# A change to a kernel

A Trainium2 kernel in raw Bass. Each change is traced through the code before it is run; then its result is given, and at the end why.

## The inputs

From the reference program:

~~~python
kernel_name = 'mk_perceiver_d1_seqx_r4_4cc269'
~~~

The reference program's inputs, by name, type and shape:

~~~text
x: float32 [8, 64, 512]
ctx_2048: float32 [8, 1601, 512]
L0_xattn_ln_w: float32 [512]
L0_xattn_ln_b: float32 [512]
L0_xattn_wq: float32 [2048, 512]
L0_xattn_wq_scale: float32 []
L0_xattn_q_in_scale: float32 [512]
L0_xattn_wqx: float32 [2048, 512]
L0_xattn_wqx_scale: float32 []
L0_xattn_qx_in_scale: float32 [512]
L0_xattn_wk: float32 [1024, 512]
L0_xattn_wk_scale: float32 []
L0_xattn_k_in_scale: float32 [512]
L0_xattn_wv: float32 [1024, 512]
L0_xattn_wv_scale: float32 []
L0_xattn_v_in_scale: float32 [512]
L0_xattn_w_kv_x: float32 [2048, 512]
L0_xattn_qln_w: float32 [128]
L0_xattn_qln_b: float32 [128]
L0_xattn_kln_w: float32 [128]
L0_xattn_kln_b: float32 [128]
L0_xattn_qxln_w: float32 [128]
L0_xattn_qxln_b: float32 [128]
L0_xattn_kxln_w: float32 [128]
L0_xattn_kxln_b: float32 [128]
L0_xattn_wproj: float32 [512, 4096]
L0_xattn_proj_w_scale: float32 []
L0_xattn_proj_in_scale: float32 []
L0_xattn_proj_smooth: float32 [4096]
L0_attn_w_qkv: float32 [512, 8192]
L0_attn_w_z: float32 [512, 4096]
L0_attn_w_b: float32 [512, 32]
L0_attn_w_a: float32 [512, 32]
L0_attn_conv_w: float32 [8192, 4]
L0_attn_dt_bias: float32 [32]
L0_attn_a_log: float32 [32]
L0_attn_norm_w: float32 [128]
L0_attn_w_out: float32 [4096, 512]
L0_ffn_gate_w: float32 [8, 512]
L0_ffn_w1: float32 [8, 1024, 512]
L0_ffn_w2: float32 [8, 512, 1024]
L0_ffn_w3: float32 [8, 1024, 512]
~~~

## The kernel

This version passes the check below. Parts that the changes do not touch are left out, as marked.

~~~python
import numpy as np
import concourse.bass as bass
from concourse import mybir
from contextlib import ExitStack
fp32 = mybir.dt.float32
f32r = mybir.dt.float32r
bf16 = mybir.dt.bfloat16
u16 = mybir.dt.uint16
ALU = mybir.AluOpType
ACT = mybir.ActivationFunctionType
AX = mybir.AxisListType
NB, SC, D = 8, 1601, 512
# ... lines 13 to 26 left out
        self.sem, self.n = sem, 0
# ... lines 28 to 31 left out
class Again:
    def __init__(self, sem, base):
        self.sem, self.base = sem, base
    def at(self, n):
        return self.sem, self.base + n
def program(nc, x_in, vec_in, row_in, const_in, wattn_in, wk_in, wv_in, ctxt_in, ctxr_in, ctxn_in, wproj_in,
            wqkv_in, wz_in, wba_in, wout_in, gate_in, route_in, spare_in, moe_in, out):
    top = ExitStack()
    with top:
        def sem(name):
            return top.enter_context(nc.semaphore(name))
        def sems(name, n):
            return [sem(f"{name}{i}") for i in range(n)]
        def stack_sb(stack):
            return lambda name, shape, dt=fp32: stack.enter_context(nc.sbuf_tensor(name, shape, dt))
# ... lines 47 to 50 left out
        qk_d = dram("qk_d", [4, 128, 32, 128])
        gb_d = dram("gb_d", [128, 2, 128])
# ... lines 53 to 56 left out
        sb = stack_sb(top)
# ... lines 58 to 71 left out
        def bank(i, n=1):
            return ps[:, 512 * i:512 * (i + n)]
# ... lines 74 to 82 left out
        s12 = ExitStack()
        sb12 = stack_sb(s12)
# ... lines 85 to 88 left out
        s1 = ExitStack()
        sb1 = stack_sb(s1)
# ... lines 91 to 110 left out
        s1.close()
        d_w, d_qx = sems("d_w", 2), sems("d_qx", 4)
# ... lines 113 to 334 left out
        s2 = ExitStack()
        sb2 = stack_sb(s2)
# ... lines 337 to 355 left out
        s2.close()
        s12.close()
        d_wv, d_qb = sem("d_wv"), sem("d_qb")
        d_co, d_ct, d_cn, d_xo = sems("d_co", 2), sems("d_ct", 3), sems("d_cn", 2), sems("d_xo", 2)
        self_s, self_sub, self_exp, self_p = sem("self_s"), sem("self_sub"), sem("self_exp"), sem("self_p")
        self_turned, self_pT, self_o = sem("self_turned"), sem("self_pT"), sem("self_o")
        self_co = sems("self_co", 2)
        wk_high, wk_low = sem("wk_high"), sem("wk_low")
        ct_high, ct_low, cn_high, cn_low = sem("ct_high"), sem("ct_low"), sem("cn_high"), sem("cn_low")
        def ctxt_load(sp, n):
# ... lines 366 to 368 left out
            if i < 12:
                sp.dma_start(ctr[:, n % 3, :, :], ctxt_in[b, i]).then_inc(d_ct[n % 3], 16)
            else:
                sp.dma_start(ctr[:, n % 3, :, 0:65], ctxr_in[b]).then_inc(d_ct[n % 3], 16)
# ... lines 373 to 426 left out
        def self_max_dv(dv, i):
# ... lines 428 to 434 left out
            dv.tensor_tensor(pm[:, s, :, :].rearrange("p (g b) t -> p g b t", g=8), S,
                             am_.unsqueeze(3).to_broadcast([128, 8, 2, 64]), ALU.subtract).then_inc(self_sub, 1)
        def self_sums_dv(dv, i):
# ... lines 438 to 443 left out
            dv.tensor_tensor(pm[:, s, :, :], pm[:, s, :, :], asum[:, s, :].unsqueeze(2).to_broadcast([128, 16, 64]),
# ... lines 445 to 450 left out
        def split_ctxt_ac(ac, n):
            w = TILES[n % 13][1]
            ac.wait_ge(d_ct[n % 3], 16 * (n // 3 + 1))
# ... lines 454 to 502 left out
        def ctxn_load(sp, n):
# ... lines 504 to 509 left out
            sp.dma_start(cnr[0:w, n % 2, :], ctxn_in[b, o:o + w, :]).then_inc(d_cn[n % 2], 16)
# ... lines 511 to 711 left out
        def kn_free(eng, n):
            b, i = divmod(n, 13)
            if i == 0 and b > 0:
                eng.wait_ge(k_turned, 2 * (n - 13) + 2)
            elif i == 1 and b > 0:
                eng.wait_ge(k_turned, 2 * (n - 2) + 2)
                eng.wait_ge(p_turned, 32 * b - 4)
            elif i > 1:
                eng.wait_ge(k_turned, 2 * (n - 1) + 2)
# ... lines 721 to 829 left out
        def split_ctxn_ac(ac, n):
            b, i = divmod(n, 13)
            w = TILES[i][1]
            ac.wait_ge(d_cn[n % 2], 16 * (n // 2 + 1))
# ... lines 834 to 920 left out
        s3 = ExitStack()
        sb3 = stack_sb(s3)
# ... lines 923 to 929 left out
        s3.close()
        d_ca, d_pw = sems("d_ca", 3), sems("d_pw", 3)
# ... lines 932 to 1007 left out
        def halves_ac(ac, n, xh):
            for c in range(4):
                ac.wait_ge(res_turned, 4 * n + (4 if c == 0 else c + 1))
                ac.activation(xh[:, c, :], bank(c), ACT.Copy).then_inc(half_high, 1)
        def halves_dv(dv, n, xh, xl):
            for c in range(4):
                dv.wait_ge(half_high, 4 * n + c + 1)
                dv.tensor_tensor(xl[:, c, :], bank(c), xh[:, c, :].bitcast(fp32), ALU.subtract).then_inc(half_low, 1)
        xn4 = ca[:, 2, :, :]
        def s4_dv(dv):
            for j in range(8):
                dv.wait_ge(cat_y, j + 1)
                t = quantize_first(dv, yb3, eb3, mb3)
                dv.wait_ge(dv_step, t)
                t = vs(dv.tensor_tensor(tq3[:, :, :], yb3[:, :, :], mb3[:, :, :], ALU.add))
                dv.wait_ge(dv_step, t)
                if j >= 2:
                    dv.wait_ge(pw_used, j - 1)
                dv.tensor_tensor(cq[:, j % 2, :, :], tq3[:, :, :], mb3[:, :, :], ALU.subtract).then_inc(cat_q, 1)
            t = vs(dv.tensor_tensor(psc[:, :], row[:, 68:69], row[:, 69:70], ALU.mult))
            dv.wait_ge(dv_step, t)
            dv.wait_ge(d_x, 32)
            for i in range(4):
                dv.wait_ge(attn_out, i + 1)
                t = vs(dv.scalar_tensor_tensor(x[:, i, :], bank(i), psc[:, 0:1], x[:, i, :], ALU.mult, ALU.add))
                res_first_dv(dv, i, t)
                if i > 0:
                    res_second_dv(dv, 0, i - 1, xn4)
# ... lines 1036 to 1043 stand in the diff
        rq = sb4("rq", [128, 4, 32])
        sso = sb4("sso", [128, 4, 32])
        rms = sb4("rms", [128, 4, 32])
        s5 = ExitStack()
        sb5 = stack_sb(s5)
        beta = sb5("beta", [128, 4, 32])
        cw = sb5("cw", [128, 256])
        s5w = ExitStack()
        sb5w = stack_sb(s5w)
        wr = sb5w("wr", [128, 3, 4, 128])
        wqh = sb5w("wqh", [128, 3, 4, 128], f32r)
        wql = sb5w("wql", [128, 3, 4, 128], f32r)
        s5w.close()
        aqC = sb5("aqC", [128, 36, 128])
        aqB = sb5("aqB", [128, 32, 128])
        qk = sb5("qk", [128, 4, 4, 128])
        gz = sb5("gz", [128, 3, 512])
        cv = sb5("cv", [128, 6, 512])
        am6 = cv[:, 4:6, :].rearrange("p a (j k) -> p (a j) k", k=32)
        wa = cv[:, 0:4, :]
        s5g = ExitStack()
        sb5g = stack_sb(s5g)
        nbr = sb5g("nbr", [128, 4, 32])
        gg = sb5g("gg", [128, 4, 32])
        wba = sb5g("wba", [128, 4, 64])
        wbah = sb5g("wbah", [128, 4, 64], f32r)
        wbal = sb5g("wbal", [128, 4, 64], f32r)
        baT = sb5g("baT", [128, 512])
        u0 = sb5g("u0", [128, 4, 32])
        u1 = sb5g("u1", [128, 4, 32])
        u2 = sb5g("u2", [128, 4, 32])
        ea = sb5g("ea", [128, 32])
        sq = sb5g("sq", [128, 2, 512])
        ssq = sb5g("ssq", [128, 32, 4])
        gT = sb5g("gT", [128, 2, 128])
        s5g.close()
        mt = sb5("mt", [128, 2, 8, 128])
        xt = sb5("xt", [128, 3, 8, 128])
        aqA = sb5("aqA", [128, 32, 128])
        gb = sb5("gb", [128, 4, 4, 2, 64])
        kqs = sb5("kqs", [128, 4, 256])
        zz = sb5("zz", [128, 32, 32])
        aq = (aqA, aqB, aqC, aqA)
        tmp = lnw[:, 0:256]
        s5.close()
        d_wba, d_cw, d_gt = sem("d_wba"), sem("d_cw"), sem("d_gt")
        d_wr, d_qo = sems("d_wr", 3), sems("d_qo", 3)
        wba_high, wba_low, ba_done, baT_out = sem("wba_high"), sem("wba_low"), sem("ba_done"), sem("baT_out")
        ba_turned, gate_exp, gate_add, gate_sp, g_sum = sem("ba_turned"), sem("gate_exp"), sem("gate_add"), sem("gate_sp"), sem("g_sum")
        g_done, ngc_out = sem("g_done"), sem("ngc_out")
        qkv_high, qkv_split, qkv_done = sem("qkv_high"), sem("qkv_split"), sem("qkv_done")
        tap0, conv_out, silu_out, cv_turned = sem("tap0"), sem("conv_out"), sem("silu_out"), sem("cv_turned")
        sq_out, sq_sum, vb_out = sem("sq_out"), sem("sq_sum"), sem("vb_out")
        rn_sqrt, rn_neg, norms_dv, g_turned, gT_out = sem("rn_sqrt"), sem("rn_neg"), sem("norms_dv"), sem("g_turned"), sem("gT_out")
        gz_split, gz_out = Again(self_o, 8), Again(self_pT, 4)
        d_gz = [Again(d_qx[2], 64), Again(d_qx[3], 64), Again(d_qb, 128)]
        d_qk, d_gb, d_at = sems("d_qk", 2), sems("d_gb", 2), sems("d_at", 4)
        d_am, d_z, d_xt = Again(d_wv, 32), Again(d_ca[0], 48), [Again(d_co[0], 64), Again(d_co[1], 64), Again(d_ca[2], 32)]
        d_mt = [Again(d_pw[2], 32), Again(d_xo[0], 512)]
        kq_done, kqs_out, zeroed = Again(ln_var, 2), Again(ln_rs, 2), Again(ln_done, 8)
        g_masked, b_scaled, decay = Again(x_turned, 4), Again(lnT_done, 4), Again(quant_y, 4)
        aq_out, at_out, sso_out = Again(quant_x, 4), Again(w_high, 12), Again(w_split, 12)
        solved, apA, apB = Again(proj, 48), Again(hn_var, 10), Again(hn_rs, 10)
        apC, apD, apA_out = Again(hn_nm, 10), Again(hn_ac, 10), Again(hn_dv, 10)
        apB_out, apC_out, apD_out = Again(turned, 40), Again(heads_out, 40), Again(vv_out, 8)
# ... lines 1109 to 1117 stand in the diff
            slots = {}
            for k in range(c):
                slots[cv_slot(k)] = k
            return slots.get(cv_slot(c))
        def stage_order():
            pending = None
            def solving(i):
                for k in range(31, 0, -1):
                    yield "solve", i, k
                yield "solved", i, 0
            def building(n):
                nonlocal pending
                yield "build", n, 0
# ... lines 1131 to 1138 stand in the diff
                pending = None
            def some(steps, n):
                for _ in range(n):
                    if (step := next(steps, None)) is not None:
                        yield step
            todo = list(range(16))
            steps = solving(0)
            for s in range(NPOS + 3):
                if s + 2 < NPOS:
                    yield "split", s + 2, 0
                for lag, name in ((2, "silu"), (3, "turn")):
                    if 0 <= s - lag < NPOS and conv_of(s - lag) is not None:
                        yield name, conv_of(s - lag), 0
                if s == 35:
                    yield "norm1", 0, 0
                if s < NPOS:
                    yield "mm", s, 0
                if s == 36:
                    yield "norm2", 0, 0
                if s == 38:
                    yield "start", 0, 0
                if s >= 41 and s % 3 != 2 and todo:
# ... lines 1161 to 1181 stand in the diff
                yield from some(steps, 2)
                if 0 <= t - 1 < 32:
                    yield "p1", t - 1, 0
                for _ in range(2 if t < 3 else 1):
                    if todo:
                        yield from building(todo.pop(0))
                if t == 13:
                    yield from built()
                if 0 <= t - 2 < 32:
                    yield "p2", t - 2, 0
# ... lines 1192 to 1204 stand in the diff
                if t >= 2 and t % 2 == 0 and t // 2 + 1 < 16:
                    yield "fetch_coupling", t // 2 + 1, 0
                if t >= 13:
                    for _ in range(2):
                        if squares <= t - 4 and squares < 32:
                            yield "square", squares, 0
                            squares += 1
                            if squares % 2 == 0:
                                yield "rms", squares // 2 - 1, 0
                if t in (20, 28, 31, 33):
                    yield ("ahead", "ahead_split", "ahead_gate", "ahead_scale")[(20, 28, 31, 33).index(t)], 0, 0
            while squares < 32:
                yield "square", squares, 0
                squares += 1
                if squares % 2 == 0:
                    yield "rms", squares // 2 - 1, 0
        def pair(a):
            return a.rearrange("p (k h) t -> p k h t", k=2)
        def kq_of(n, a, b=None):
            v = kqs[:, n % 4, :].rearrange("p (k a t) -> p k a t", k=2, a=2)[:, :, a, :]
            if b is None:
                return v.unsqueeze(2).to_broadcast([128, 2, 2, 64])
            return v[64 * b:64 * b + 64, :, :].unsqueeze(2).to_broadcast([64, 2, 2, 64])
        def at_of(n):
            return kqs[:, n % 4, :].rearrange("p (h t) -> p h t", h=4)
# ... lines 1230 to 1256 stand in the diff
            sp.wait_ge(*zeroed.at(10))
            if n >= 3:
                sp.wait_ge(*apC.at(2 * n - 4))
            for q in range(4):
                sp.dma_start(xt[32 * q:32 * q + 32, n % 3, :, 32 * q:32 * q + 32],
                             z_d[n // 4, q, 8 * (n % 4):8 * (n % 4) + 8].rearrange("h j k -> j h k")).then_inc(d_xt[n % 3].sem, 16)
        def fetch_coupling(sp, n):
            sp.wait_ge(*zeroed.at(10))
            for q in range(4):
                sp.wait_ge(d_at[q], 16 * len(range(q, 2 * n + 2, 4)))
            if n >= 2:
                sp.wait_ge(*apB.at(2 * n - 2))
            for b in range(2):
                sp.dma_start(mt[64 * b:64 * b + 32, n % 2, :, 64 * b + 32:64 * b + 64],
                             at_d[n // 4, 64 * b:64 * b + 32, 8 * (n % 4):8 * (n % 4) + 8, 32:64]).then_inc(d_mt[n % 2].sem, 16)
        def s5_sp(sp):
            sp.wait_ge(res_turned, 4)
            sp.dma_start(wba[:, :, :], wba_in).then_inc(d_wba, 16)
            sp.dma_start(cw[:, :], vec_in[:, 65:321]).then_inc(d_cw, 16)
            for s in range(5):
                chunk_load(sp, s)
            for step, i, k in stage_order():
                n = i
# ... lines 1280 to 1287 stand in the diff
                                 cv[:, i % 6, :].rearrange("p (i t) -> p i t", i=4)).then_inc(d_qo[i % 3], 16)
                elif step == "norm2":
                    sp.wait_ge(gT_out, 1)
                    sp.dma_start(gb_d, gT[:, :, :]).then_inc(d_gt, 16)
                elif step == "start":
                    sp.wait_ge(d_gt, 16)
                    for q in range(3):
                        sp.wait_ge(d_qo[q], 16 * (11 if q < 2 else 10))
                    for q in range(2):
                        core_load(sp, q)
                elif step == "load" and i < 16:
                    core_load(sp, i)
                elif step == "second":
                    sp.wait_ge(*at_out.at(i + 1))
                    sp.dma_start(at_d[i // 8, :, 4 * (i % 8):4 * (i % 8) + 4, :], at_of(i)).then_inc(d_at[i % 4], 16)
                elif step == "system":
                    for q in range(4):
                        sp.wait_ge(d_at[q], 16 * len(range(q, 8 * i + 8, 4)))
                    if i == 0:
                        sp.wait_ge(cv_turned, 30)
                        for q in range(3):
                            sp.wait_ge(d_qo[q], 16 * (11 if q < 2 else 10))
                    else:
                        sp.wait_ge(*solved.at(i))
                    for q in range(4):
                        c = 32 * (q % 2)
                        sp.dma_start(am6[32 * q:32 * q + 32, :, :],
# ... lines 1315 to 1324 left out
        def chunk_split_ac(ac, s):
            ac.wait_ge(d_wr[s % 3], 16 * (s // 3 + 1))
            if s >= 3:
                ac.wait_ge(qkv_done, s - 2)
            ac.activation(wqh[:, s % 3, :, :], wr[:, s % 3, :, :], ACT.Copy).then_inc(qkv_high, 1)
        def s5_ac(ac):
            halves_ac(ac, 0, xh)
# ... lines 1332 to 1342 left out
            ac.activation(ea[:, :], row[:, 32:64], ACT.Exp).then_inc(gate_sp, 1)
            chunk_split_ac(ac, 0)
            chunk_split_ac(ac, 1)
            ac.wait_ge(d_cw, 16)
            for step, i, k in stage_order():
                n = i
                if step == "split":
                    chunk_split_ac(ac, i)
                elif step == "silu":
                    ac.wait_ge(conv_out, i + 1)
                    ac.activation(cv[:, cv_slot(i), :], cv[:, cv_slot(i), :], ACT.Silu).then_inc(silu_out, 1)
                elif step == "turn" and i < 32:
                    ac.wait_ge(cv_turned, i + 1)
                    if i >= 2:
                        ac.wait_ge(sq_sum, i - 1)
                    ac.activation(sq[:, i % 2, :], bank(6 + i % 2), ACT.Square).then_inc(sq_out, 1)
                elif step == "norm1":
                    ac.wait_ge(sq_sum, 32)
                    ac.activation(rn[:, :, :, :].rearrange("p i a k -> p a k i"),
                                  ssq[:, :, :].rearrange("p (a k) i -> p a k i", a=2),
                                  ACT.Sqrt, bias=eps6[:, 0:1]).then_inc(rn_sqrt, 1)
                elif step == "norm2":
                    ac.wait_ge(g_turned, 1)
                    ac.activation(gT[:, 0, :], bank(5)[:, 0:128], ACT.Copy, scale=-1.0)
                    ac.activation(gT[:, 1, :], bank(5)[:, 128:256], ACT.Copy).then_inc(gT_out, 1)
                elif step == "mm":
# ... lines 1369 to 1375 stand in the diff
                    else:
                        old = cv_former(c)
                        if old is not None:
                            ac.wait_ge(cv_turned, old + 1)
                            if old < 32:
                                ac.wait_ge(d_qo[old % 3], 16 * (old // 3 + 1))
                        ac.activation(cv[:, cv_slot(c), :], bank(i % 3), ACT.Copy, scale=cw[:, 4 * c + 3:4 * c + 4]).then_inc(tap0, 1)
                elif step == "build":
                    ac.wait_ge(*kq_done.at(n + 1))
                    if n >= 4:
                        ac.wait_ge(d_at[n % 4], 16 * (n // 4))
                    src = bank(3 + n % 2 if n < 16 else n % 2).rearrange("p (k a t) -> p k a t", k=2, a=2)
                    dst = kqs[:, n % 4, :].rearrange("p (k a t) -> p k a t", k=2, a=2)
                    for a in range(2):
                        for b in range(2):
                            r = 64 * b
                            f = ac.activation(dst[r:r + 64, a, :, :], src[r:r + 64, a, :, r:r + 64], ACT.Copy,
                                              scale=rn[r:r + 64, n // 8, 1, 2 * (n % 8) + a:2 * (n % 8) + a + 1])
# ... lines 1394 to 1400 stand in the diff
                    ac.wait_ge(*apA.at(n + 1))
                    if n >= 4:
                        ac.wait_ge(*apD.at(n - 3))
                    ac.activation(wa[:, n % 4, :], bank(3 + n % 5), ACT.Copy).then_inc(apA_out.sem, 1)
                elif step == "p2":
                    ac.wait_ge(*apC.at(n + 1))
                    ac.activation(wa[:, n % 4, :], bank(3 + n % 5), ACT.Copy).then_inc(apC_out.sem, 1)
                elif step == "square":
                    ac.wait_ge(*apD_out.at(n + 1))
                    if n >= 3:
                        ac.wait_ge(*sso_out.at(n - 2))
                    else:
                        ac.wait_ge(*d_gz[n].at(16 * (11 if n < 2 else 10)))
                    for h in range(4):
                        hd = 4 * (n % 8) + h
                        f = ac.activation(gz[:, n % 3, 128 * h:128 * h + 128], vb[:, n // 8, hd, :], ACT.Square,
                                          accum_out=sso[:, n // 8, hd:hd + 1])
                    f.then_inc(sso_out.sem, 1)
                elif step == "ahead_split":
                    ac.wait_ge(*apD.at(24))
                    for h in range(2):
                        split_o_ac(ac, 0, h)
                elif step == "ahead_gate":
                    for h in range(2):
                        gate_silu_ac(ac, 0, h)
                elif step == "ahead_scale":
                    for q in range(3):
                        og_ac(ac, q)
        def s5_po(po):
            po.wait_ge(res_turned, 4)
            for s in range(2):
                qkv_split_po(po, s)
            flat = [a[:, :, :].rearrange("p h t -> p (h t)") for a in aq]
            for step, i, k in stage_order():
                n = i
                if step == "split" and conv_of(i) is not None:
                    qkv_split_po(po, i)
                    if 4 <= i < 12:
                        po.memset(flat[(i - 4) // 4][:, 1024 * (i % 4):1024 * (i % 4) + 1024], 0.0).then_inc(zeroed.sem, 1)
                elif step == "start":
                    po.wait_ge(d_gt, 16)
                    po.memset(mt[:, :, :, :], 0.0).then_inc(zeroed.sem, 1)
                    po.memset(xt[:, :, :, :], 0.0).then_inc(zeroed.sem, 1)
                elif step == "back":
                    po.wait_ge(qkv_done, NPOS)
# ... lines 1446 to 1452 stand in the diff
                    po.tensor_tensor(pair(b), pair(b), kq_of(n, 0), ALU.mult).then_inc(b_scaled.sem, 1)
                elif step == "rms":
                    j, h = n // 4, 8 * (n % 4)
                    po.wait_ge(*rms_in.at(n + 1))
                    po.tensor_tensor(rms[:, j, h:h + 8], sso[:, j, h:h + 8], half[:, 0:8], ALU.pow).then_inc(rms_out.sem, 1)
        def qkv_split_po(po, s):
            po.wait_ge(qkv_high, s + 1)
            po.tensor_tensor(wql[:, s % 3, :, :], wr[:, s % 3, :, :], wqh[:, s % 3, :, :].bitcast(fp32),
                             ALU.subtract).then_inc(qkv_split, 1)
        def s5_pe(pe):
            pe.wait_ge(wba_low, 1)
            for c in range(4):
                pe.wait_ge(half_low, c + 1)
                f = three(pe, bank(4)[0:64, :], wbah[:, c, :], wbal[:, c, :], xh[:, c, :], xl[:, c, :], c == 0, c == 3)
            f.then_inc(ba_done, 1)
            pe.wait_ge(baT_out, 1)
            for i in range(4):
                f = pe.transpose(bank(3)[:, 64 * i:64 * i + 64], baT[0:64, 128 * i:128 * i + 128], ident[0:64, 0:64])
            f.then_inc(ba_turned, 1)
            pe.wait_ge(g_sum, 1)
            pe.matmul(bank(5)[:, 0:128], ubd, gg[:, :, :].rearrange("p i h -> p (i h)"), start=True, stop=True).then_inc(g_done, 1)
            for step, i, k in stage_order():
                n = i
                if step == "turn":
                    w = i % 2
                    pe.wait_ge(silu_out, i + 1)
                    if i == 0:
                        pe.wait_ge(gate_add, 1)
                    elif i == 1:
                        pe.wait_ge(ngc_out, 1)
                    elif i - 2 < 32:
                        pe.wait_ge(sq_out, i - 1)
                    else:
                        pe.wait_ge(vb_out, i - 2 - 32 + 1)
                    for q in range(4):
                        f = pe.transpose(bank(6 + w)[:, 128 * q:128 * q + 128], cv[:, cv_slot(i), 128 * q:128 * q + 128], ident)
                    f.then_inc(cv_turned, 1)
                elif step == "mm":
                    split_done(pe, i)
# ... lines 1492 to 1498 stand in the diff
                        f = three(pe, bank(i % 3), wqh[:, i % 3, q, :], wql[:, i % 3, q, :], xh[:, q, :], xl[:, q, :], q == 0, q == 3)
                    f.then_inc(qkv_done, 1)
                elif step == "norm2":
                    pe.wait_ge(ngc_out, 1)
                    pe.transpose(bank(5)[:, 0:128], ngc[:, :, :].rearrange("p i h -> p (i h)"), ident)
                    pe.wait_ge(rn_neg, 1)
                    pe.transpose(bank(5)[:, 128:256], nbr[:, :, :].rearrange("p i h -> p (i h)"), ident).then_inc(g_turned, 1)
                elif step == "build":
                    pe.wait_ge(d_qk[n // 2 % 2], 16 * (n // 4 + 1))
# ... lines 1508 to 1515 stand in the diff
                    pe.wait_ge(conv_out, 64)
                    pe.wait_ge(*kqs_out.at(16))
                elif step == "p0":
                    f = n // 2 % 3
                    pe.wait_ge(*d_xt[f].at(64 * (n // 6 + 1)))
                    if n >= 5:
                        pe.wait_ge(*apD_out.at(n - 4))
                    for h in range(4):
                        g = pe.matmul(bank(3 + n % 5)[:, 128 * h:128 * h + 128], xt[:, f, 4 * (n % 2) + h, :],
                                      vb[:, n // 8, 4 * (n % 8) + h, :], start=True, stop=True)
                    g.then_inc(apA.sem, 1)
                elif step == "p1":
                    f = n // 2 % 2
                    pe.wait_ge(*d_mt[f].at(32 * (n // 4 + 1)))
                    pe.wait_ge(*apA_out.at(n + 1))
                    for h in range(4):
                        g = pe.matmul(bank(3 + n % 5)[:, 128 * h:128 * h + 128], mt[:, f, 4 * (n % 2) + h, :],
                                      wa[:, n % 4, 128 * h:128 * h + 128], start=True, stop=True)
                    g.then_inc(apB.sem, 1)
                elif step == "p2":
                    f = n // 2 % 3
                    pe.wait_ge(*apB_out.at(n + 1))
                    for h in range(4):
                        g = pe.matmul(bank(3 + n % 5)[:, 128 * h:128 * h + 128], xt[:, f, 4 * (n % 2) + h, :],
                                      wa[:, n % 4, 128 * h:128 * h + 128], start=True, stop=True)
                    g.then_inc(apC.sem, 1)
# ... lines 1542 to 1548 left out
        def gz_split_dv(dv, s):
            dv.wait_ge(qkv_high, s + 1)
            dv.tensor_tensor(wql[:, s % 3, :, :], wr[:, s % 3, :, :], wqh[:, s % 3, :, :].bitcast(fp32),
                             ALU.subtract).then_inc(gz_split.sem, 1)
        def s5_dv(dv):
            halves_dv(dv, 0, xh, xl)
# ... lines 1555 to 1561 left out
            dv.tensor_tensor(u1[:, :, :], ba[:, :, 32:64], row[:, 0:32].unsqueeze(1).to_broadcast([128, 4, 32]),
# ... lines 1563 to 1568 left out
            dv.scalar_tensor_tensor(gg[:, :, :], u1[:, :, :], -1.0, ea[:, :].unsqueeze(1).to_broadcast([128, 4, 32]),
# ... lines 1570 to 1573 left out
            for step, i, k in stage_order():
                n = i
                if step == "split" and conv_of(i) is None:
                    gz_split_dv(dv, i)
                elif step == "turn":
# ... lines 1579 to 1582 left out
                    else:
                        dv.wait_ge(cv_turned, i + 1)
                        dv.tensor_tensor(vb[:, :, i - 32, :], bank(6 + w).rearrange("p (i d) -> p i d", i=4),
                                         beta[:, :, i - 32:i - 31].to_broadcast([128, 4, 128]), ALU.mult).then_inc(vb_out, 1)
                elif step == "norm1":
                    dv.wait_ge(dv_step, t_beta)
                    dv.wait_ge(rn_sqrt, 1)
                    t = vs(dv.reciprocal(rn[:, :, :, :], rn[:, :, :, :]))
                    dv.wait_ge(dv_step, t)
                    for q in range(4):
                        f = dv.scalar_tensor_tensor(
                            nbr[:, q, :].rearrange("p (k a) -> p k a", a=2), beta[:, q, :].rearrange("p (k a) -> p k a", a=2),
                            -1.0, rn[:, q, 1, :].unsqueeze(2).to_broadcast([128, 16, 2]), ALU.mult, ALU.mult)
                    f.then_inc(rn_neg, 1)
                    for q in range(4):
                        f = dv.tensor_scalar(
                            rq[:, q, :].rearrange("p (k a) -> p k a", a=2),
                            rn[:, q, 0, :].unsqueeze(2).to_broadcast([128, 16, 2]), float(128.0 ** -0.5), None, ALU.mult)
                    f.then_inc(norms_dv, 1)
                elif step == "mm" and conv_of(i) is not None:
                    c = conv_of(i)
                    src = bank(i % 3).rearrange("p (b s) -> p b s", b=NB)
                    dst = cv[:, cv_slot(c), :].rearrange("p (b s) -> p b s", b=NB)
                    dv.wait_ge(tap0, c + 1)
                    for j in (1, 2, 3):
                        f = dv.scalar_tensor_tensor(dst[:, :, j:64], src[:, :, 0:64 - j], cw[:, 4 * c + 3 - j:4 * c + 4 - j],
                                                    dst[:, :, j:64], ALU.mult, ALU.add)
                        if j < 3:
# ... lines 1611 to 1617 stand in the diff
                        dv.wait_ge(*zeroed.at(8))
                    elif j == 2:
                        dv.wait_ge(*zeroed.at(14))
                    else:
                        dv.wait_ge(*apD.at(n - 24 + 1))
                    for r in range(2):
                        f = dv.tensor_tensor(pair(aq[j][64 * r:64 * r + 64, h:h + 4, 64 * r:64 * r + 64]),
                                             pair(g[64 * r:64 * r + 64, :, :]), kq_of(n, 1, r), ALU.mult)
                    f.then_inc(aq_out.sem, 1)
                    dv.wait_ge(*b_scaled.at(n + 1))
                    dv.wait_ge(*aq_out.at(n + 1))
                    dv.tensor_tensor(at_of(n), b, g, ALU.mult).then_inc(at_out.sem, 1)
                elif step == "solve":
                    if k == 31:
                        if i > 0:
                            dv.wait_ge(*d_z.at(16 * i))
                        t = vs(dv.memset(zz[:, :, :], 0.0))
                        dv.wait_ge(dv_step, t)
                        t = vs(dv.memset(zz[:, :, :].rearrange("p j k -> p (j k)")[:, 0:1024:33], 1.0))
                        dv.wait_ge(*d_am.at(64 * (i + 1)))
                    w = 32 - k
                    tv = tmp[:, 0:k * w].rearrange("p (j c) -> p j c", j=k)
                    dv.wait_ge(dv_step, t)
                    t = vs(dv.tensor_tensor(tv, am6[:, 0:k, k:k + 1].to_broadcast([128, k, w]),
                                            zz[:, k:k + 1, k:32].to_broadcast([128, k, w]), ALU.mult))
                    dv.wait_ge(dv_step, t)
                    f = dv.tensor_tensor(zz[:, 0:k, k:32], zz[:, 0:k, k:32], tv, ALU.add)
# ... lines 1645 to 1652 left out
                elif step == "p3":
                    j, h = n // 8, 4 * (n % 8)
                    dv.wait_ge(*apD.at(n + 1))
                    dv.tensor_tensor(vb[:, j, h:h + 4, :], bank(3 + n % 5).rearrange("p (h d) -> p h d", h=4),
                                     rq[:, j, h:h + 4].unsqueeze(2).to_broadcast([128, 4, 128]), ALU.mult).then_inc(apD_out.sem, 1)
# ... lines 1658 to 1664 left out
        s7 = ExitStack()
        sb7 = stack_sb(s7)
# ... lines 1667 to 1682 left out
        s7.close()
        s4.close()
        d_or, d_gr = [Again(d_qx[0], 64), Again(d_pw[0], 48)], [Again(d_qx[1], 64), Again(d_ca[1], 48), Again(d_pw[1], 48)]
        o_high, o_low, gr_silu = Again(self_exp, 4), Again(self_p, 4), Again(self_turned, 4)
        og_out, og_turned, gated = Again(kx_var, 104), Again(kx_rs, 104), Again(kx_nm, 104)
        ot_high, ot_low, out_done = Again(kx_done, 104), Again(kn_ac, 104), Again(kn_dv, 104)
# ... lines 1689 to 1793 left out
        s8 = ExitStack()
        sb8 = stack_sb(s8)
# ... lines 1796 to 1829 left out
        before = sb8("before", [128, 4, 8])
# ... lines 1831 to 1839 left out
        s8.close()
        d_out = sem("d_out")
        d_mr, d_xs, d_sorted, d_acc = sems("d_mr", RAW), sems("d_xs", 2), sem("d_sorted"), sem("d_acc")
        gw_high, gw_low, lg_done = Again(pc_turned, 64), Again(pcT_out, 64), Again(xo_done, 64)
        lgT_out, lg_turned, lg_sub, lg_exp = Again(xo_out, 64), Again(cat_y, 8), Again(cat_q, 8), Again(pw_high, 8)
        sel_out, ranked, pos_out, eb_out = Again(pw_split, 8), Again(attn_out, 4), Again(pw_used, 7), Again(wba_high, 1)
        mo_high, mo_low, mine_out = Again(k_turned, 208), Again(k_out, 208), Again(scored, 128)
        up1_done, up3_done, down_done = Again(neg_max, 64), Again(p_exp, 64), Again(qkv_done, 96)
        h_silu, h_mul, h_turned = Again(p_turned, 256), Again(p_high, 256), Again(p_low, 256)
        h_high, h_low, y_out = Again(pv_done, 64), Again(pc_out, 64), Again(qkv_split, 64)
        xs_turned, xT_high, xT_low, row_kept = Again(tap0, 64), Again(conv_out, 64), Again(silu_out, 64), Again(cv_turned, 64)
        tagged, token_kept, wrow_out = Again(sq_out, 32), Again(sq_sum, 32), Again(vb_out, 32)
# ... lines 1852 to 1854 left out
        def chunk_consumed(eng, q):
            u, k = CHUNKS[q]
            eng.wait_ge(*(up1_done, up3_done, down_done)[k].at(u + 1))
        def chunk_low(eng, q):
            eng.wait_ge(*mo_low.at(q + 1))
# ... lines 1860 to 2053 left out
        def over8(a):
            return a.unsqueeze(2).to_broadcast([128, 4, 8])
        def route_dv(dv):
# ... lines 2057 to 2071 left out
            for i in range(4):
                mine = pb[:, i, :].unsqueeze(2).to_broadcast([128, 8, 8])
                other = pb[:, i, :].unsqueeze(1).to_broadcast([128, 8, 8])
# ... lines 2075 to 2101 left out
            dv.tensor_copy(xn8[:, :, 520:528].bitcast(mybir.dt.int32), rt[:, 260:264].unsqueeze(2).to_broadcast([128, 4, 8])).then_inc(tagged.sem, 1)
# ... lines 2103 to 2106 left out
            t = vs(dv.tensor_tensor(cmp0[:, 0, :, 0:4], bank(5)[:, 96:104].unsqueeze(2).to_broadcast([128, 8, 4]),
                                    rt[:, 256:260].unsqueeze(1).to_broadcast([128, 8, 4]), ALU.is_gt))
# ... lines 2109 to 2111 left out
            t = vs(dv.tensor_tensor(cmp1[:, 0, :, :], nblk[:, :].unsqueeze(1).to_broadcast([128, 8, 8]), later[:, :, :], ALU.mult))
# ... lines 2113 to 2115 left out
            t = vs(dv.scalar_tensor_tensor(slot[:, :, :], base[:, :].unsqueeze(1).to_broadcast([128, 4, 8]), 128.0, rank,
# ... lines 2117 to 2119 left out
            t = vs(dv.tensor_tensor(pick[:, :, :, :], slot[:, :, :].unsqueeze(2).to_broadcast([128, 4, 2, 8]),
# ... lines 2121 to 2126 left out
            t = vs(dv.tensor_tensor(cmpj[:, :, :], nblk[:, :].unsqueeze(1).to_broadcast([128, NBLK, 8]),
                                    rt[:, 272:272 + NBLK].unsqueeze(2).to_broadcast([128, NBLK, 8]), ALU.is_le))
# ... lines 2129 to 2132 left out
            dv.tensor_tensor(mine8[:, :, :], ebf[:, :].unsqueeze(2).to_broadcast([128, NBLK, 8]),
                             rt[:, 264:272].unsqueeze(1).to_broadcast([128, NBLK, 8]), ALU.is_equal).then_inc(mine_out.sem, 1)
# ... lines 2135 to 2249 left out
def kernel(**inputs):
    import concourse.bacc as bacc
    from concourse.bass_utils import run_bass_kernel_spmd
# ... lines 2253 to 2263 left out
~~~

## The check

Each version is built for the chip and then run in the instruction-level simulator with its race detector on. The run must end, and the outputs must be finite and agree with the reference within bounds. A version can fail by a data race, a semaphore race, a deadlock, NaN or inf, wrong values, a read of memory that it has not written, or a refusal by the build. The simulator fills memory that was never written with NaN and refuses most reads of bytes that still belong to an earlier tile. The race detector takes semaphore waits and drains, with what follows from them, as order. Queue order serves between TensorE's matmuls and transposes, except in the row-tile case below; on another engine it does not order a compute instruction's write after an earlier compute instruction's read, whatever the distance. It also counts as data races, when nothing orders them, two engines on one PSUM bank and 32-partition quadrant, reads included; two matmuls from different row tiles of one tiling mode into one bank and quadrant; and two Pool instructions in which different Q7 cores both read or both write the same 16 partitions, the cores being counted from each operand's start partition. A wait on an engine's compute instruction covers its earlier compute instructions. Most reads of SBUF or PSUM bytes last written under another tensor's name are refused, padding included.

## Change 1, to the kernel above

~~~diff
--- before.py
+++ after.py
@@ -1036,8 +1036,13 @@
             res_second_dv(dv, 0, 3, xn4)
         s4 = ExitStack()
         sb4 = stack_sb(s4)
-        xh = sb4("xh", [128, 4, 512], f32r)
-        xl = sb4("xl", [128, 4, 512], f32r)
+        s4x = ExitStack()
+        sb4x = stack_sb(s4x)
+        xh = sb4x("xh", [128, 4, 512], f32r)
+        xl = sb4x("xl", [128, 4, 512], f32r)
+        s4x.close()
+        gb2 = sb4("gb2", [128, 4, 4, 2, 64])
+        qk2 = sb4("qk2", [128, 4, 4, 128])
         vb = sb4("vb", [128, 4, 32, 128])
         ngc = sb4("ngc", [128, 4, 32])
         rn = sb4("rn", [128, 4, 2, 16])
@@ -1109,9 +1114,9 @@
         rms_in, rms_out = Again(self_s, 4), Again(self_sub, 4)
         NPOS = 96
         def conv_of(s):
-            return s if s < 32 else None if s < 64 else s - 32
-        def place_of(c):
-            return c if c < 32 else c + 32
+            return s if s < 32 else None if s % 2 == 0 else 32 + (s - 32) // 2
+        def gate_of(s):
+            return (s - 32) // 2 if s >= 32 and s % 2 == 0 else None
         def cv_slot(c):
             return c % 6 if c < 32 else c % 4
         def cv_former(c):
@@ -1131,8 +1136,10 @@
                 if pending is not None:
                     yield "second", pending, 0
                 pending = n
-                if n % 2 == 0 and n >= 2:
+                if n % 2 == 0 and 2 <= n < 16:
                     yield "load", n // 2 + 1, 0
+                if n % 2 == 0 and n >= 18:
+                    yield "load", n // 2 + 3, 0
             def built():
                 nonlocal pending
                 yield "second", pending, 0
@@ -1161,21 +1168,26 @@
                     yield from building(todo.pop(0))
                 if s == 54:
                     yield "system", 0, 0
-                if s >= 57:
-                    yield from some(steps, 2 if s < 64 else 1)
+                if s >= 58:
+                    yield from some(steps, 1 if s < 64 or s > 80 else 2)
                 if s == 68:
                     yield from built()
-                if s == 88:
+                    yield "load", 9, 0
+                if s == 77:
                     yield from steps
                     yield "system", 1, 0
+                if s == 80:
+                    steps = solving(1)
+                if s == 88:
                     for p in range(3):
                         yield "fetch", p, 0
                     for p in range(2):
                         yield "fetch_coupling", p, 0
             yield "back", 0, 0
+            yield "load", 10, 0
+            yield "load", 11, 0
             todo = list(range(16, 32))
             squares, fetched, solved_to = 0, 3, 0
-            steps = solving(1)
             for t in range(36):
                 if t < 32:
                     yield "p0", t, 0
@@ -1192,13 +1204,13 @@
                 yield from some(steps, 3)
                 if 0 <= t - 3 < 32:
                     yield "p3", t - 3, 0
-                if t in (6, 14, 22):
+                if t in (5, 13, 21):
                     yield from steps
-                    solved_to = (6, 14, 22).index(t) + 1
+                    solved_to = (5, 13, 21).index(t) + 1
                     if solved_to < 3:
                         yield "system", solved_to + 1, 0
-                if t in (7, 15):
-                    steps = solving(2 if t == 7 else 3)
+                if t in (6, 14):
+                    steps = solving(2 if t == 6 else 3)
                 while fetched < 16 and 2 * fetched <= t + 3 and fetched // 4 <= solved_to:
                     yield "fetch", fetched, 0
                     fetched += 1
@@ -1230,27 +1242,33 @@
         def split_done(eng, s):
             c = conv_of(s)
             if c is None:
-                eng.wait_ge(*gz_split.at(s - 31))
+                eng.wait_ge(*gz_split.at(gate_of(s) + 1))
             else:
                 eng.wait_ge(qkv_split, c + 1)
         def chunk_load(sp, s):
             if s >= 3:
                 split_done(sp, s - 3)
             c = conv_of(s)
-            sp.dma_start(wr[:, s % 3, :, :], wqkv_in[c] if c is not None else wz_in[s - 32]).then_inc(d_wr[s % 3], 16)
+            sp.dma_start(wr[:, s % 3, :, :], wqkv_in[c] if c is not None else wz_in[gate_of(s)]).then_inc(d_wr[s % 3], 16)
         def gz_store(sp, t):
             sp.wait_ge(*gz_out.at(t + 1))
             sp.dma_start(gz_d[t], gz[:, t % 3, :]).then_inc(d_gz[t % 3].sem, 16)
+        def gb_of(n):
+            return (gb2 if n >= 16 and n % 8 >= 4 else gb)[:, n % 4, :, :, :]
+        def qk_of(n):
+            return (qk2 if n >= 16 and n % 8 >= 4 else qk)[:, n % 4, :, :]
         def core_load(sp, m):
-            f = 2 * (m % 2)
-            if m >= 2:
-                sp.wait_ge(*at_out.at(2 * m - 2))
+            f, over = 2 * (m % 2), m >= 8 and m % 4 >= 2
+            if m in (10, 11):
+                sp.wait_ge(qkv_done, NPOS)
+            elif m >= 2:
+                former = 2 * m - 2 if m < 10 else 2 * m - 6
+                sp.wait_ge(*at_out.at(former))
+                sp.wait_ge(*kq_done.at(former))
             for b in range(2):
-                sp.dma_start(gb[64 * b:64 * b + 64, f:f + 2, :, :, :].rearrange("p f h a t -> p (f h) a t"),
+                sp.dma_start((gb2 if over else gb)[64 * b:64 * b + 64, f:f + 2, :, :, :].rearrange("p f h a t -> p (f h) a t"),
                              gb_d[8 * m:8 * m + 8, :, 64 * b:64 * b + 64].unsqueeze(0).to_broadcast([64, 8, 2, 64])).then_inc(d_gb[m % 2], 16)
-            if m >= 2:
-                sp.wait_ge(*kq_done.at(2 * m - 2))
-            sp.dma_start(qk[:, f:f + 2, :, :].rearrange("p f a t -> p (f a) t"),
+            sp.dma_start((qk2 if over else qk)[:, f:f + 2, :, :].rearrange("p f a t -> p (f a) t"),
                          qk_d[m // 4, :, 8 * (m % 4):8 * (m % 4) + 8, :]).then_inc(d_qk[m % 2], 16)
         def fetch(sp, n):
             sp.wait_ge(*d_z.at(16 * (n // 4 + 1)))
@@ -1280,8 +1298,8 @@
                 if step == "mm":
                     if i + 5 < NPOS:
                         chunk_load(sp, i + 5)
-                    if 33 <= i < 65:
-                        gz_store(sp, i - 33)
+                    if gate_of(i - 1) is not None:
+                        gz_store(sp, gate_of(i - 1))
                 elif step == "turn" and i < 32:
                     sp.wait_ge(silu_out, i + 1)
                     sp.dma_start(qk_d[:, :, 2 * (i % 16) + (1 if i < 16 else 0), :].rearrange("i p t -> p i t"),
@@ -1369,7 +1387,7 @@
                     c = conv_of(i)
                     ac.wait_ge(qkv_done, i + 1)
                     if c is None:
-                        t = i - 32
+                        t = gate_of(i)
                         if t >= 3:
                             ac.wait_ge(*d_gz[t % 3].at(16 * (t // 3)))
                         ac.activation(gz[:, t % 3, :], bank(i % 3), ACT.Copy).then_inc(gz_out.sem, 1)
@@ -1394,7 +1412,7 @@
                     f.then_inc(kqs_out.sem, 1)
                     ac.wait_ge(*g_masked.at(n + 1))
                     for h in range(4):
-                        g = gb[:, n % 4, h, 0, :]
+                        g = gb_of(n)[:, h, 0, :]
                         f = ac.activation(g, g, ACT.Exp, bias=ngc[:, n // 8, 4 * (n % 8) + h:4 * (n % 8) + h + 1])
                     f.then_inc(decay.sem, 1)
                 elif step == "p0":
@@ -1446,7 +1464,7 @@
                     for q in range(4):
                         po.memset(flat[2][:, 1024 * q:1024 * q + 1024], 0.0).then_inc(zeroed.sem, 1)
                 elif step == "build":
-                    g, b = gb[:, n % 4, :, 0, :], gb[:, n % 4, :, 1, :]
+                    g, b = gb_of(n)[:, :, 0, :], gb_of(n)[:, :, 1, :]
                     po.wait_ge(d_gb[n // 2 % 2], 32 * (n // 4 + 1))
                     po.tensor_tensor(g, g, negm.unsqueeze(1).to_broadcast([128, 4, 64]), ALU.add).then_inc(g_masked.sem, 1)
                     po.wait_ge(*kqs_out.at(n + 1))
@@ -1492,7 +1510,7 @@
                     if i >= 3:
                         old = conv_of(i - 3)
                         if old is None:
-                            pe.wait_ge(*gz_out.at(i - 3 - 31))
+                            pe.wait_ge(*gz_out.at(gate_of(i - 3) + 1))
                         else:
                             pe.wait_ge(conv_out, old + 1)
                     for q in range(4):
@@ -1508,8 +1526,8 @@
                     if n >= 2:
                         pe.wait_ge(*kqs_out.at(n - 1))
                     for a in range(2):
-                        f = pe.matmul(bank(3 + n % 2 if n < 16 else n % 2)[:, 256 * a:256 * a + 256], qk[:, n % 4, 2 * a, :],
-                                      qk[:, n % 4, 2 * a:2 * a + 2, :].rearrange("p a t -> p (a t)"), start=True, stop=True)
+                        f = pe.matmul(bank(3 + n % 2 if n < 16 else n % 2)[:, 256 * a:256 * a + 256], qk_of(n)[:, 2 * a, :],
+                                      qk_of(n)[:, 2 * a:2 * a + 2, :].rearrange("p a t -> p (a t)"), start=True, stop=True)
                     f.then_inc(kq_done.sem, 1)
                 elif step == "back":
                     pe.wait_ge(vb_out, 32)
@@ -1611,7 +1629,7 @@
                             dv.wait_ge(dv_step, vs(f))
                     f.then_inc(conv_out, 1)
                 elif step == "second":
-                    g, b = gb[:, n % 4, :, 0, :], gb[:, n % 4, :, 1, :]
+                    g, b = gb_of(n)[:, :, 0, :], gb_of(n)[:, :, 1, :]
                     j, h = n // 8, 4 * (n % 8)
                     dv.wait_ge(*decay.at(n + 1))
                     if j < 2:
~~~

### Trace

1. Hunks in order.
- Hunk 1: `xh`, `xl` move to scope `s4x`, closed at once; `gb2`, `qk2` follow.
- Hunk 2: `conv_of` and `gate_of` interleave conv and gate chunks from position 32; `place_of` is removed.
- Hunk 3: load numbers inside `building`.
- Hunk 4: solver steps, system 1 at 77, `solving(1)` at 80, loads 9, 10 and 11.
- Hunk 5: drains of the solver at t 5, 13, 21.
- Hunk 6: `split_done`, `chunk_load`, `gb_of`, `qk_of`, `core_load` (`d_gb`, `d_qk`).
- Hunk 7: `gz_store` places.
- Hunks 8 to 13: ACT `t = gate_of(i)`, and `gb_of`/`qk_of` in build and second; the PE `gz_out` wait.

2. Space. `xh` and `xl` are 2048 words each, 8192 bytes. `gb2` is 4*4*2*64 = 2048 words and `qk2` is 4*4*128 = 2048 words. The new pair lies exactly over the old pair, so growth is 0 bytes.

3. Do loads 10 and 11 overwrite `xh` or `xl` while matmuls read them? `if m in (10, 11): sp.wait_ge(qkv_done, NPOS)` waits for the 96th increment, and the gate-vector matmuls that read `xh` come earlier on PE. The writers in `halves_ac` and `halves_dv` are behind PE's `half_low` waits. Ordered.

4. Position map. s=32 gives gate 0, s=33 conv 32, s=94 gate 31, s=95 conv 63. All 64 convs and 32 gates appear once. Pool takes conv splits, DVE gate splits. At s=33 `split_done` wants `qkv_split` 33, and Pool has then made 32+1. At s=34 `gz_split` wants 2, after gates 32 and 34. The `wql[s%3]` writer waits `qkv_high` s+1, which ACT gives after `qkv_done` s-2. The slot is free.

5. PSUM banks `i % 3`. For i=36 the former is 33, conv 32: `conv_out` 33. For i=37 the former is 34: `gz_out.at(2)`. For i=95 the former is 92, gate 30: `gz_out.at(31)`. Right counts.

6. Does build 17, writing bank 1, meet ACT's read of mm 94 (94 % 3 = 1, gate 31)? Formerly the last three were convs. "back" waits `conv_out` 64. DVE reaches that after `tap0` 64, which ACT issues at mm 95, after the gate copy of mm 94. A wait covers the earlier instructions of that engine, so the read is finished.

7. Conv slots. c=32, slot 0, former 30: turn 30 is yielded at s=33 before mm 33. c=33, slot 1, former 31: turn at 34, mm at 35. c=36, former 32: turn at 36, mm at 41. From c=32 on only slots 0 to 3 are used, so `am6` (slots 4, 5), filled after `cv_turned` 30, is untouched. c=63 is turned at s=98, the last trip of `range(99)`.

8. Gate stores. `gate_of(i - 1)` is set for i=33, 35, ..., 95, giving stores 0..31. ACT's reuse wait for t=3 is `d_gz[0]` 16, store 0, issued by SP at i=33; t=3 is mm 38. The totals 11, 11, 10 match the square step.

9. Which loads appear? 0 and 1 at start; n=2..14 give 2..8; then 9, 10, 11; n=18, 20, 22, 24 give 12, 13, 14, 15; n=26 onward fails `i < 16`. All are present and in order, so `d_gb` count m//2+1 still fits `32 * (n // 4 + 1)`.

10. Buffer reuse. m=8 lands on blocks 12, 13: former 14. m=9 on 14, 15: former 16, met by `built()` before it. m=12 on 16, 17: former 18, and second 17 precedes it in `building(18)`. m=13 on 18, 19: 20. m=14 in `gb2` on 20, 21: 22. m=15 on 22, 23: 24. `over` (10, 11, 14, 15) agrees with n % 8 >= 4 for n 20..23 and 28..31. Both `at_out` and `kq_done` are awaited before either buffer is written, and `at_out` is behind the Pool scaling and ACT Exp. Every half of `gb2`, and all of `qk2`, is written under its own name before the build reads it.

11. Can load 10 feed the wait meant for load 8? Build 16 waits `d_gb[0]` 160. Loads 0, 2, 4, 6, 8 give 160; load 10 may add 32 more, and SP has no wait on `d_gb` between them. Formerly load 10 waited `at_out` 18, behind build 16. The Trainium skill's DMA page warns that two DMAs in flight on one semaphore can fill each other's count. This may be a weakness on silicon, and the same question stands for 9/11 and for `d_qk`.

12. Would the check report it? A printed case tests that. Store i of "turn" increments `d_qo[i % 3]` after only `silu_out`. Store 0 and store 3 share `d_qo[0]`. ACT's first wait on it is at mm 6 (`16 * (0 // 3 + 1)` = 16), yet SP issues store 3 after silu 3, yielded at s=5. So store 3 can be in flight at that wait, behind store 0 on one SP queue, and this version passes. The detector thus evidently lets increments of one issuing queue stand in issue order. Loads 8 and 10 are of that same form, both on SP. In time load 8 is also issued near the middle of the interleave, tens of positions before load 10. The concern stays as the leading risk, not as a certain failure.

13. Solver. `solving(0)` has 32 steps. s=58..63 takes 6, s=64..76 two each, and nothing is left to drain at 77; `system 1` then waits `solved` 1 and `d_at` for 16 blocks, all stored after `built()` at 68. At 80 `solving(1)` starts; s=81..98 takes 18 steps. Its DVE waits on DMAs are `d_z` 16, stored by SP at 76, and then `d_am` 128, issued by SP at 77. SP has chunks up to 81 loaded then, and DVE needs chunk 79 at most. No cycle. The solver's `t` keeps its last `vs` value, since the mm step waits on `vs(f)` directly.

14. Second half. Builds: t=0..2 make 16..21, t=3 makes 22, t=5 makes 24 with second 23. `system 2` at t=5 wants 6 stores on each `d_at`, blocks 0..23: present. `system 3` at t=13 comes after `built()` at 13: 8 each, present. Fetch 4 needs `solved_to` 1 at t=5, before p0 at t=8; fetch 8 goes at t=13, before t=16.

15. SP queue. Load 10 waits for all 96 positions; nothing PE or ACT needs for those is queued behind it, as chunk loads ended at i=90. The tail of `s5_sp` and the later users of the space after `s4.close()` are left out and are not judged.

16. Weighing. Geometry, counts, banks and stage order all close. The riskiest new access is the prefetch of blocks 20..23 over `xh`/`xl`, closed by `sp.wait_ge(qkv_done, NPOS)`. The remaining threat is the shared `d_gb`/`d_qk` count of step 11, which would appear as a semaphore race; the `d_qo` pattern suggests that the check accepts it. The forecast is a pass with that reservation.

Verdict before the run: it passes the check (chance of passing: 69 in 100).

### Result

The version failed with a semaphore race.

~~~text
SemaphoreRace: SP (I-1214) increments semaphore 237:d_gb0 from 192 to 208 and is not ordered after Pool (I-16048)'s wait for it >= 192, which can be met by SP (I-1201) (incremented it to 176), SP (I-1202) (incremented it to 192) and also by SP (I-1202) (incremented it to 192) and this update: on hardware the wait may pass after either.
~~~

## Trying a fix

The wait for 192 on `d_gb0` is that of build 20 or 21, `32 * (n // 4 + 1)`, for load 10. I-1201 and I-1202 are load 10's two halves, 160 to 176 to 192; I-1214 is the first half of load 12. Load 12 waits only for `at_out` and `kq_done` 18, which prove block 17, because `former = 2 * m - 2 if m < 10 else 2 * m - 6` follows the doubled buffers while the semaphores still alternate by `m % 2`. Its increment is ordered neither after the Pool wait nor after load 10's arrival. Step 11 suspected this form at 8/10; 11/13, 12/14 and `d_qk` share it. SP must see the previous load of the same parity landed on both semaphores. Returning to `2 * m - 2` would undo the prefetch.

~~~diff
--- before.py
+++ after.py
@@ -1266,4 +1266,7 @@
                 sp.wait_ge(*at_out.at(former))
                 sp.wait_ge(*kq_done.at(former))
+            if m >= 10:
+                sp.wait_ge(d_gb[m % 2], 32 * (m // 2))
+                sp.wait_ge(d_qk[m % 2], 16 * (m // 2))
             for b in range(2):
                 sp.dma_start((gb2 if over else gb)[64 * b:64 * b + 64, f:f + 2, :, :, :].rearrange("p f h a t -> p (f h) a t"),
~~~

Load m now starts only after the m // 2 earlier loads of its parity have landed, so its increments follow those that every earlier Pool or PE wait counted. For load 12 the counts are 192 and 96. Each awaited load is already issued on SP, with its own conditions met, so no cycle arises, and no space is added. The remaining risk is a second fault in the left-out tail, where the space of `gb2` and `qk2` or reused semaphores may matter. Chance of passing: 76 in 100.

The patched version passed the check.

The run confirms that, with SP waiting for the earlier same-parity load on `d_gb` and `d_qk`, the check passes; it was not run on a chip. The patch cures the fault and gives up the overlap of two same-parity loads from load 10 on. The `d_qk` wait and the other load pairs were not tested alone. The "must" of the try is too strict: a semaphore for each of the four buffer slots, with its own counts, would also separate the increments. The unchanged `d_qo` stores 0 and 3 deserve the same look.

## Why change 1 failed

An increment that a wait did not count is safe when ordered after that wait, or after the increments that it counted. The reported race itself shows that issue from SP alone gives neither. Before change 1, load 12 waited `at_out` for `2 * m - 2`, that is 22, behind Pool's work on block 21. The Trainium skill's DMA page warns that two DMAs in flight can fill each other's count, so a chip is exposed too (not run).

The trace in hindsight. Step 12 went wrong. It concluded that "The detector thus evidently lets increments of one issuing queue stand in issue order" from a passing `d_qo` pattern. The message refutes that for two loads on SP. Why `d_qo` passes is not shown by the printed evidence, and it gave no ground for closing step 11.

Step 11 had the right mechanism but named loads 8/10 and 9/11, while the message concerns loads 10/12. The 8/10 pair was not reported; in the patched version load 10 waits until load 8 has landed.

Steps 9 and 10 checked that counts and data reuse fit, and never asked whether load 12's increments follow the wait that load 10 feeds. Step 16 then carried the mistaken leniency into the forecast. Step 13 has a harmless slip in a count: "mm" 77 comes before `system 1`, so SP has issued the chunks up to 82, not 81.

To carry over. When a deeper prefetch relaxes a load's reuse wait, recheck the completion semaphores as well as the buffers: see that each new increment is ordered after the consumer's wait for the previous load on that semaphore, or after that load's own completion increments, or give the loads separate semaphores, even when all loads come from one queue.
